# A change to a kernel

A Trainium2 kernel in raw Bass. Each change is traced through the code before it is run; then its result is given, and at the end why.

## The inputs

From the reference program:

~~~python
kernel_name = 'mk_conv_attn_hybrid_d2_conv_nhwc256_r4_432037'
~~~

The reference program's inputs, by name, type and shape:

~~~text
x: float32 [4, 16, 16, 64]
L0_conv_offset_w: float32 [3, 3, 64, 27]
L0_conv_offset_b: float32 [1, 1, 1, 27]
L0_conv_dcn_weight: float32 [64, 64, 3, 3]
L1_attn_w_qkv: float32 [768, 64]
L1_attn_w_out: float32 [64, 256]
L1_attn_b_out: float32 [64]
L1_attn_w1: float32 [256, 64]
L1_attn_wv: float32 [256, 64]
L1_attn_w2: float32 [64, 256]
L1_attn_ln1_g: float32 [64]
L1_attn_ln1_b: float32 [64]
L1_attn_ln2_g: float32 [64]
L1_attn_ln2_b: float32 [64]
L1_ffn_U_i: float32 [64, 64]
L1_ffn_V_i: float32 [64, 64]
L1_ffn_b_i: float32 [64]
L1_ffn_U_f: float32 [64, 64]
L1_ffn_V_f: float32 [64, 64]
L1_ffn_b_f: float32 [64]
L1_ffn_U_c: float32 [64, 64]
L1_ffn_V_c: float32 [64, 64]
L1_ffn_b_c: float32 [64]
L1_ffn_U_o: float32 [64, 64]
L1_ffn_V_o: float32 [64, 64]
L1_ffn_b_o: float32 [64]
~~~

## The kernel

This version passes the check below. Parts that the changes do not touch are left out, as marked.

~~~python
from contextlib import ExitStack
import numpy as np
import concourse.bass as bass
from concourse import mybir
F32 = mybir.dt.float32
BF16 = mybir.dt.bfloat16
ALU = mybir.AluOpType
ACT = mybir.ActivationFunctionType
AX = mybir.AxisListType
P = 128
B, SIDE, C = 4, 16, 64
N = SIDE * SIDE
TAPS = 9
OFFS = 3 * TAPS
OFFS2 = 2 * OFFS
ZC = TAPS * C // 2
HALVES = N // P
NHEADS, HD = 8, 32
HG = NHEADS * HD // P
HPG = NHEADS // HG
DFF = 256
FT = DFF // P
TT = 32
NT = N // TT
STEPS = TT
HC = C // 2
RING = 2 * STEPS
HATS_AT = 3
DISTANCES_AT = 1
SOONER = 3
OM_TILE = 32
BATCH = 3
TOKENS_AT = (4, 7, 10)
CHANNELS_AT = (5, 8, 11)
KEYS_AT = (6, 9)
VALUES_AT = (6, 9)
SLOTS = 2 * BATCH
TURNS = 3
SOON = 2
UNIT_RING = 4
FIRST = -9
EXP_SHIFT = 20.0
HEADS = (11, 19)
FIRST_TILE_FROM = 18
RESIDUALS = 16
PROJECT = 18
SUMMED = 21
WIDEN = 20
GELU = 20
PROJECTED = 19
GATED = 22
PRODUCT = 23
NARROW = 24
NARROWED = 26
STATS = (21, 26, 28)
AGGR = (22, 26, 29)
CENTRED = (24, 27)
SCALED = (25, 28, 30)
CELL_INPUT = 30
CELL_READY = 31
LEAD = 32
OUT_LAG = 2
GN_EPS = LN_EPS = 1e-5
COLS_LOAD = 5632
COLS_GROUPS = 2560
NS_STEP = 780
NS_FILL = 54
MOST = 3 * 512
COLS_EARLY = 512
NS_SCORES, NS_TURN, NS_WEIGH, NS_QUERIES = 570, 300, 320, 580
NS_PROJECT, NS_WIDEN, NS_NARROW, NS_INPUT, NS_PRELOAD, NS_STATES = 430, 545, 420, 140, 600, 210
K_ID, K_PAIR = 0, P
K_BASE = K_PAIR + P
K_GRID = K_BASE + HALVES * TAPS * 2
K_SUM = K_GRID + SIDE
K_END = K_SUM + OFFS2
CW_OW, CW_OB = 0, TAPS * OM_TILE
CW_END = CW_OB + 1
AW_QKV, AW_OUT, AW_W1, AW_WV = 0, 768, 768 + HG * C, 768 + HG * C + DFF
AW_W2 = AW_WV + DFF
AW_BO = AW_W2 + FT * C
AW_END = AW_BO + 1
LW_V, LW_U, LW_END = 0, 3 * C, 6 * C
VEC_BO, VEC_G1, VEC_B1, VEC_G2, VEC_B2 = range(5)
def hybrid_kernel(nc, x_fm2, x_fm, conv_w, dcn_w, attn_w, lstm_w, vecs, consts, out):
    ctx = ExitStack()
    with ctx:
        def sb(name, shape, dt=F32):
            return ctx.enter_context(nc.sbuf_tensor(name, shape, dt))
        def bank(name):
            return ctx.enter_context(nc.psum_tensor(name, [P, 512], F32))
        def sem(name):
            return ctx.enter_context(nc.semaphore(name))
        X2 = sb("X2", [P, 2, N])
        X = sb("X", [C, B, N])
        CW = sb("CW", [P, CW_END])
        DW = sb("DW", [P, TAPS * C])
        AW = sb("AW", [P, AW_END])
        LW = sb("LW", [C + 1, LW_END])
        VEC = sb("VEC", [P, 5, C])
        K = sb("K", [P, K_END])
# ... lines 102 to 105 left out
        OW = CW[:, CW_OW:CW_OB].rearrange("p (t o) -> p t o", t=TAPS)
        OB = CW[:, CW_OB:CW_OB + 1]
# ... lines 108 to 114 left out
        XN = sb("XN", [P, 2, SIDE + 2, SIDE + 2])
        XC = sb("XC", [P, 2, N])
        OM = sb("OM", [P, 2, N])
        POS = sb("POS", [P, 2, HALVES, 2, 2 * TAPS])
        MK = sb("MK", [P, 2, HALVES, 2, TAPS])
        HAT = sb("HAT", [P, B, HALVES, TAPS, 2, SIDE])
        A = sb("A", [P, SLOTS, HALVES, N])
        AT = sb("AT", [P, SLOTS, 2, HALVES, P])
        Z = sb("Z", [P, 2, B, TAPS, C])
        T0F = sb("T0F", [C, B, N])
        T0 = sb("T0", [P, NT, C])
        st0 = sb("st0", [P, B, HALVES, 9])
        mv0 = sb("mv0", [P, B, HALVES, 2])
        rs0 = sb("rs0", [P, B, HALVES])
        T0T = sb("T0T", [P, B, HALVES, C])
        YT = sb("YT", [P, B, HALVES, 2, C])
        Y = sb("Y", [P, NT, C])
        YB = sb("YB", [P, NT, C])
        TB = sb("TB", [P, NT, C])
        YF = sb("YF", [P, B, N])
        KF = sb("KF", [P, HG, B, N])
        V = sb("V", [P, B, HALVES, NHEADS * HD])
        QS = sb("QS", [P, HG, B, TT])
        nmax = sb("nmax", [P, UNIT_RING])
        rinv = sb("rinv", [P, UNIT_RING])
        E = sb("E", [P, UNIT_RING, N])
        ET = sb("ET", [P, UNIT_RING, HALVES, P])
        O = sb("O", [P, HG, TT, B])
        AY = sb("AY", [P, P])
        R1 = sb("R1", [P, C])
        R2 = sb("R2", [P, C])
        X1 = sb("X1", [P, C])
        GE = sb("GE", [P, FT, P])
        FF = sb("FF", [P, FT, P])
        st = sb("st", [P, 3, 9])
        mv = sb("mv", [P, 3, 2])
        rs = sb("rs", [P, 3, 1])
        half_neg = sb("half_neg", [P, NT])
        T1 = sb("T1", [P, NT, C])
        LN3 = sb("LN3", [P, C])
        XT = sb("XT", [C + 1, NT, TT, B])
        VW = sb("VW", [P, 3, C])
        UW = sb("UW", [C + 1, 3, C])
        H = sb("H", [P, RING, B])
        SU = sb("SU", [C, B, 3])
        TO = sb("TO", [C, B])
        OUT = sb("OUT", [P, 2, C])
        FB = sb("FB", [P, 512], BF16)
        banks = [bank(f"bank{i}") for i in range(8)]
        b_misc, b_om, b_omt = banks[0], (banks[1], banks[7]), (banks[2], banks[6])
        b_z = [(banks[i], banks[j]) for i, j in ((3, 4), (5, 6), (0, 1), (3, 4), (5, 3), (6, 7), (5, 3), (6, 7))]
        b_at = [banks[2], banks[0], banks[1]]
        b_cv = banks[4:6]
        b_x, b_y, b_k = banks[3], banks[6], banks[7]
        b_c0, b_c1, b_cs, b_s0, b_s1, b_et, b_pv, b_t = banks
        b_cell = [b_c0, b_c1]
        b_s = [b_s0, b_s1]
        b_s_first = [b_s1, b_c1, b_et, b_s1, b_c1, b_s0, b_pv, b_t]
        b_et_first, b_pv_first, b_pv_last = b_cs, b_c0, b_et
        b_et_last = {5: b_s1, 6: b_c1, 7: b_s0}
        CS = b_cs[C:P, 0:3 * B].rearrange("p (b q) -> p b q", q=3)
        TC = b_cs[C:P, 3 * B:4 * B]
        GT = b_cs[0:C, 0:3 * B].rearrange("p (b q) -> p b q", q=3)
        ld_x, ld_x1, ld_cw, ld_dw, ld_aw, ld_lw, ld_k, ld_v, zeroed, fb_zero, cs_zero = (sem(n) for n in (
            "ld_x", "ld_x1", "ld_cw", "ld_dw", "ld_aw", "ld_lw", "ld_k", "ld_v", "zeroed", "fb_zero", "cs_zero"))
        eps_set = sem("eps_set")
        v_link = sem("v_link")
        gn_sent, gn_avg, gn_var, gn_rs, xn_done, xc_done = (sem(n) for n in (
            "gn_sent", "gn_avg", "gn_var", "gn_rs", "xn_done", "xc_done"))
        om_mm, om_sb, omt_done, mask_act, pos_done, dist, hat_abs, hat_act = (sem(n) for n in (
            "om_mm", "om_sb", "omt_done", "mask_act", "pos_done", "dist", "hat_abs", "hat_act"))
        z_mm, z_sb, a_done, at_mm, at_sb, cv_mm, t0f_done = (sem(n) for n in (
            "z_mm", "z_sb", "a_done", "at_mm", "at_sb", "cv_mm", "t0f_done"))
        t0_mm, t0_sb, ln0_st, ln0_mv, ln0_rs, y_done, yt_mm, yf_done = (sem(n) for n in (
            "t0_mm", "t0_sb", "ln0_st", "ln0_mv", "ln0_rs", "y_done", "yt_mm", "yf_done"))
        t0_moved, y_moved, e_first = sem("t0_moved"), sem("y_moved"), sem("e_first")
        k_mm, k_sb, v_mm, v_sb, yb_done = (sem(n) for n in ("k_mm", "k_sb", "v_mm", "v_sb", "yb_done"))
        q_mm, q_done, s_mm, s_max, e_done, e_inv, e_norm, et_mm, et_sb, pv_mm, o_done = (sem(n) for n in (
            "q_mm", "q_done", "s_mm", "s_max", "e_done", "e_inv", "e_norm", "et_mm", "et_sb", "pv_mm", "o_done"))
        yf_mm, o_early = sem("yf_mm"), sem("o_early")
        y_mm, r_done, ay_done, h_mm, ge_done, ff_done, ff_mm, t_mv, t_rs, t1_done, ln3_done, xt_mm, xt_done = (
            sem(n) for n in ("y_mm", "r_done", "ay_done", "h_mm", "ge_done", "ff_done", "ff_mm", "t_mv",
                             "t_rs", "t1_done", "ln3_done", "xt_mm", "xt_done"))
        centred, x1_done = sem("centred"), sem("x1_done")
        s_neg, gated = sem("s_neg"), sem("gated")
        st_done = sem("st_done")
        lw_done, ig_mm, o_mm, gates, o_gate, u_done, cell, tanh_c, h_done = (sem(n) for n in (
            "lw_done", "ig_mm", "o_mm", "gates", "o_gate", "u_done", "cell", "tanh_c", "h_done"))
        out_mm, out_add, stored = (sem(n) for n in ("out_mm", "out_add", "stored"))
        block = ctx.enter_context(nc.Block())
        GROUPS = [(b, k) for b in range(B) for k in range(TAPS)]
        UNITS = [(hg, b) for hg in range(HG) for b in range(B)]
        NU = len(UNITS)
        LAST = NT * STEPS
        def start(m):
            return m * STEPS - LEAD
        def at(g):
            return [(m, g - start(m)) for m in range(NT) if (FIRST if m else FIRST_TILE_FROM) <= g - start(m) < LEAD]
        def leaving(g):
            m, o = divmod(g - OUT_LAG, STEPS)
            return m - 1 if o == 0 and 1 <= m <= NT else None
        SCORES_AT = [-3] + [2 * u - 1 for u in range(1, NU)]
        EXP_AT = [2 * u for u in range(NU)]
        SUM_AT = [2 * u + 1 for u in range(NU)]
        TURN_AT = [2 * u + 2 for u in range(NU)]
        TURNED_AT = [2 * u + 3 for u in range(NU)]
        WEIGH_AT = [2 * u + 4 for u in range(NU)]
        def queries_at(m):
            return -6 if m == 1 else -9
        EVERY = range(start(0) + FIRST_TILE_FROM, LAST + OUT_LAG + 2)
        def unit(m, u):
            return UNITS[u] if m else (u % HG, u // HG)
        def score_bank(m, u):
            return b_s[u % 2] if m else b_s_first[u]
        def turned_bank(m, u):
            return (b_et if m else b_et_last.get(u, b_et_first))[:, 0:N]
        def sum_of(m, u):
            return score_bank(m, u)[:, N:N + 1]
        def normalised_on_pool(n):
            return n if n <= NU - 2 else max(NU, n) - 2
        def queries_ready(m):
            return B + m
        def gate_out(m, gate, rows, cols):
            half, place = ((0, 0), (0, P), (C, 0))[gate]
            return b_cell[m % 2][half + rows.start:half + rows.stop, place + cols.start:place + cols.stop]
# ... lines 240 to 260 left out
        def _(pool):
# ... lines 262 to 277 left out
            def first_root(b):
                pool.wait_ge(ln0_mv, b + 1)
                nc.gpsimd.tensor_tensor(rs0[:, b, :], mv0[:, b, :, 1], half_neg[:, 0:HALVES], ALU.pow).then_inc(ln0_rs, 1)
            def residuals(m):
                if m == 0:
                    pool.wait_ge(ld_v, 16)
                    pool.wait_ge(y_moved, 16 * B * P // TT)
                nc.gpsimd.tensor_tensor(YB[:, m, :], Y[:, m, :], VEC[:, VEC_BO, :], ALU.add).then_inc(yb_done, 1)
                if m == 0:
                    pool.wait_ge(t0_moved, 16 * B * P // TT)
                nc.gpsimd.tensor_tensor(TB[:, m, :], T0[:, m, :], VEC[:, VEC_B2, :], ALU.add).then_inc(yb_done, 1)
            def inverse_root(m, j):
                i = 3 * m + j + 1
                pool.wait_ge(t_mv, i)
                nc.gpsimd.tensor_tensor(rs[:, j, :], mv[:, j, 1:2], half_neg[:, 0:1], ALU.pow).then_inc(t_rs, 1)
            def normalised(m, u):
                i = NU * m + u
                pool.wait_ge(e_inv, i + 1)
                r = i % UNIT_RING
                nc.gpsimd.tensor_scalar(E[:, r, :], E[:, r, :], rinv[:, r:r + 1], 1.0, ALU.mult, ALU.mult
                                        ).then_inc(e_norm, 1)
# ... lines 299 to 303 left out
            for g in EVERY:
                for m, o in at(g):
                    if m > 0 and o == RESIDUALS:
                        residuals(m)
                    if m > 0 and o in SUM_AT:
                        normalised(m, SUM_AT.index(o))
                    if o in AGGR:
                        inverse_root(m, AGGR.index(o))
        @block.tensor
        def _(pe):
            def fill(cols, idle):
                while cols >= 128:
                    n = min(cols, 512)
                    nc.tensor.matmul(idle[:, 0:n], FB[:, 0:P], FB[:, 0:n], start=True, stop=True)
                    cols -= n
            pe.wait_ge(fb_zero, 1)
            fill(COLS_LOAD, banks[7])
            pe.wait_ge(ld_k, 16)
            pe.wait_ge(gn_sent, 2)
            nc.tensor.matmul(b_misc[:, 0:4], pair, gme[:].rearrange("p j s -> p (j s)"),
                             start=True, stop=True).then_inc(gn_avg, 1)
            fill(COLS_GROUPS, banks[7])
            pe.wait_ge(ld_cw, 16)
            def offsets(j):
                pe.wait_ge(xn_done, j + 1)
                for t in range(TAPS):
                    dy, dx = t // 3, t % 3
                    for h in range(2):
                        r = slice(C * h, C * (h + 1))
                        q = OM_TILE * (2 * h + t % 2)
                        mm = nc.tensor.matmul(b_om[j][q:q + OM_TILE, 0:N].rearrange("p (y x) -> p y x", y=SIDE),
                                              OW[r, t, :], XN[r, j, dy:dy + SIDE, dx:dx + SIDE],
                                              start=(t < 2), stop=(t >= TAPS - 2))
                mm.then_inc(om_mm, 1)
            def offsets_turned(j):
                pe.wait_ge(om_sb, j + 1)
                if j == 1:
                    pe.wait_ge(z_sb, 4)
                for h in range(HALVES):
                    mm = nc.tensor.matmul(b_omt[j][:, OFFS2 * h:OFFS2 * (h + 1)], OM[:, j, P * h:P * (h + 1)], partials,
                                          start=True, stop=True)
                mm.then_inc(omt_done, 1)
            def z(i):
                j, pt, m = i // 4, i // 2 % 2, i % 2
                if i == 3:
                    pe.wait_ge(z_sb, 2)
                elif i == 5:
                    pe.wait_ge(pos_done, 2)
                    pe.wait_ge(mask_act, 2)
                elif i >= 6:
                    pe.wait_ge(z_sb, 2 * (i - 1))
                for h in range(2):
                    r = slice(C * h, C * (h + 1))
                    nc.tensor.matmul(b_z[i][h][:, 0:ZC], XC[r, j, P * pt:P * (pt + 1)], DW[r, ZC * m:ZC * (m + 1)],
                                     start=True, stop=True).then_inc(z_mm, 1)
            offsets(0)
            pe.wait_ge(ld_dw, 16)
            pe.wait_ge(xc_done, 2)
            z(0)
            offsets_turned(0)
            for i in range(1, 4):
                z(i)
            offsets(1)
            def turn(g):
                pe.wait_ge(a_done, g + 1)
                if g == 0:
                    pe.wait_ge(pos_done, 1)
                    pe.wait_ge(mask_act, 1)
                elif g < TURNS:
                    pe.wait_ge(z_sb, 6)
                else:
                    pe.wait_ge(at_sb, g - TURNS + 1)
                for pt in range(2):
                    for h in range(HALVES):
                        q = 2 * pt + h
                        mm = nc.tensor.transpose(b_at[g % TURNS][:, P * q:P * (q + 1)],
                                                 A[:, g % SLOTS, h, P * pt:P * (pt + 1)], ident)
                mm.then_inc(at_mm, 1)
            def gather(g):
                b, k = GROUPS[g]
                pe.wait_ge(at_sb, g + 1)
                if k == 0:
                    pe.wait_ge(z_sb, (8, 14, 16, 16)[b])
                if k == 0 and b >= 2:
                    pe.wait_ge(t0f_done, 2 * (b - 1))
                for pt in range(2):
                    mm = nc.tensor.matmul(b_cv[b % 2][C * pt:C * (pt + 1), 0:N], Z[:, pt, b, k, :],
                                          AT[:, g % SLOTS, pt, :, :], start=(k == 0), stop=(k == TAPS - 1))
                mm.then_inc(cv_mm, 1)
            def tokens(b):
                pe.wait_ge(t0f_done, 2 * (b + 1))
                if b == 0:
                    pe.wait_ge(z_sb, 14)
                else:
                    pe.wait_ge(yf_done, b)
                for h in range(HALVES):
                    mm = nc.tensor.transpose(b_x[:, C * h:C * (h + 1)], T0F[:, b, P * h:P * (h + 1)], ident[0:C, 0:C])
                mm.then_inc(t0_mm, 1)
            def channels(b):
                pe.wait_ge(y_done, b + 1)
                for h in range(HALVES):
                    mm = nc.tensor.transpose(b_x[:, P * h:P * (h + 1)], YT[:, b, h, :, :].rearrange("p d c -> p (d c)"),
                                             ident)
                mm.then_inc(yt_mm, 1)
            def keys_queries(b):
                pe.wait_ge(ld_aw, 16)
                pe.wait_ge(yf_done, b + 1)
                if b == 0:
                    pe.wait_ge(z_sb, 4 * B)
                else:
                    pe.wait_ge(v_sb, 2 * b)
                for hg in range(HG):
                    r = slice(C * hg, C * (hg + 1))
                    nc.tensor.matmul((b_y, b_k)[hg][:, 0:N], AW[r, AW_QKV + 256 + P * hg:AW_QKV + 256 + P * (hg + 1)],
                                     YF[r, b, :], start=True, stop=True).then_inc(k_mm, 1)
                for hg in range(HG):
                    if b == B - 1:
                        mm = nc.tensor.matmul(b_x[:, TT * hg:TT * (hg + 1)], AW[0:C, AW_QKV + P * hg:AW_QKV + P * (hg + 1)],
                                              YF[0:C, b, 0:TT], start=True, stop=True)
                    else:
                        r = slice(C * hg, C * (hg + 1))
                        mm = nc.tensor.matmul((b_y, b_k)[hg][:, N:N + TT], AW[r, AW_QKV + P * hg:AW_QKV + P * (hg + 1)],
                                              YF[r, b, 0:TT], start=True, stop=True)
                mm.then_inc(q_mm, 1)
            def values(b):
                pe.wait_ge(k_sb, 2 * (b + 1))
                pe.wait_ge(q_done, b + 1)
                for h in range(HALVES):
                    r = slice(C * h, C * (h + 1))
                    mm = nc.tensor.matmul((b_y, b_k)[h][:, 0:256], YF[r, b, P * h:P * (h + 1)],
                                          AW[r, AW_QKV + 512:AW_QKV + 768], start=True, stop=True)
                mm.then_inc(v_mm, 1)
            def queries(m):
                pe.wait_ge(et_sb, NU * m)
                pe.wait_ge(r_done, 2 * m - 1)
                for hg in range(HG):
                    mm = nc.tensor.matmul(b_et[:, P * hg:P * (hg + 1)], AW[0:C, AW_QKV + P * hg:AW_QKV + P * (hg + 1)],
                                          YF[0:C, :, TT * m:TT * (m + 1)], start=True, stop=True)
                mm.then_inc(q_mm, 1)
            def scores(m, u):
                hg, b = unit(m, u)
                i = NU * m + u
                if m == 0:
                    pe.wait_ge(k_sb, 2 * (b + 1))
                    pe.wait_ge(q_done, b + 1)
                elif u == 0:
                    pe.wait_ge(q_done, queries_ready(m))
                if i == 0:
                    pe.wait_ge(t0f_done, 2 * (B - 1))
                elif i == 1:
                    pe.wait_ge(at_sb, len(GROUPS))
                elif i == 2:
                    pe.wait_ge(t0f_done, 2 * B)
                elif m == 0 and i <= 4:
                    pe.wait_ge(e_inv, i - 2)
                elif m == 0:
                    pe.wait_ge((q_done, v_sb, v_sb)[i - 5], (B, 2 * B, 2 * B)[i - 5])
                else:
                    pe.wait_ge(e_inv, i - 1)
                for h in range(HPG):
                    r = slice(HD * h, HD * (h + 1))
                    mm = nc.tensor.matmul(score_bank(m, u)[r, 0:N], QS[r, hg, b, :], KF[r, hg, b, :], start=True, stop=True)
                mm.then_inc(s_mm, 1)
            def turn_probs(m, u):
                i = NU * m + u
                if m >= 1 and u == 0:
                    pe.wait_ge(q_done, queries_ready(m))
                elif m == 0 and i >= 5:
                    pe.wait_ge(e_inv, i - 1)
                elif i >= 1:
                    pe.wait_ge(et_sb, i)
                if m == 0 and u >= NU - 2:
                    pe.wait_ge(e_first, u - (NU - 2) + 1)
                else:
                    pe.wait_ge(e_norm, normalised_on_pool(i + 1))
                for h in range(HALVES):
                    mm = nc.tensor.transpose(turned_bank(m, u)[:, P * h:P * (h + 1)],
                                             E[:, i % UNIT_RING, P * h:P * (h + 1)], ident)
                mm.then_inc(et_mm, 1)
            def weigh(m, u):
                hg, b = unit(m, u)
                i = NU * m + u
                pe.wait_ge(et_sb, i + 1)
                if m == 0:
                    pe.wait_ge(v_sb, 2 * (b + 1))
                if u == 0 and m >= 1:
                    pe.wait_ge(ff_done, m)
                if u == B and m >= 1:
                    pe.wait_ge(o_done, HG * m + 1)
                dst = b_pv if m else b_pv_last if b >= B // 2 else b_pv_first
                if m == 0 and u == NU // 2:
                    pe.wait_ge(e_inv, 3)
                for half in range(HALVES):
                    for h in range(HPG):
                        r = slice(HD * h, HD * (h + 1))
                        c = slice(P * hg + HD * h, P * hg + HD * (h + 1))
                        mm = nc.tensor.matmul(dst[r, P * hg + TT * b:P * hg + TT * (b + 1)],
                                              V[:, b, half, c], ET[:, i % UNIT_RING, half, TT * h:TT * (h + 1)],
                                              start=(half == 0), stop=(half == HALVES - 1), skip_group_check=True)
                mm.then_inc(pv_mm, 1)
            for j in range(len(GROUPS) // BATCH):
                for g in range(BATCH * j, BATCH * (j + 1)):
                    turn(g)
                if j in TOKENS_AT:
                    tokens(TOKENS_AT.index(j))
                if j in KEYS_AT:
                    keys_queries(KEYS_AT.index(j))
                if j == 1:
                    offsets_turned(1)
                if j >= 1:
                    for g in range(BATCH * (j - 1), BATCH * j):
                        gather(g)
                if 1 <= j <= 4:
                    z(3 + j)
                if j in CHANNELS_AT[:-1]:
                    channels(CHANNELS_AT.index(j))
                if j in VALUES_AT:
                    values(VALUES_AT.index(j))
            channels(2)
            for g in range(len(GROUPS) - BATCH, len(GROUPS)):
                gather(g)
            keys_queries(2)
            tokens(3)
            scores(0, 0)
            scores(0, 1)
            values(2)
            scores(0, 2)
            fill(COLS_EARLY, b_pv_first)
            channels(3)
            fill(COLS_EARLY, b_pv_first)
            keys_queries(3)
            turn_probs(0, 0)
            scores(0, 3)
            turn_probs(0, 1)
            weigh(0, 0)
            values(3)
            scores(0, 4)
            turn_probs(0, 2)
            weigh(0, 1)
            scores(0, 5)
            turn_probs(0, 3)
            weigh(0, 2)
            scores(0, 6)
            scores(0, 7)
            turn_probs(0, 4)
            weigh(0, 3)
            pe.wait_ge(e_inv, 5)
            fill(COLS_EARLY, b_et_last[6])
            turn_probs(0, 5)
            turn_probs(0, 6)
            weigh(0, 4)
            turn_probs(0, 7)
            weigh(0, 5)
            weigh(0, 6)
            weigh(0, 7)
            def project_turned(m, hg):
                pe.wait_ge(o_done, HG * m + hg + 1)
                if m == 0:
                    pe.wait_ge(o_early, 1)
                if hg == 0 and m >= 1:
                    pe.wait_ge(xt_done, m)
                if hg == 0 and m >= 2:
                    pe.wait_ge(out_add, m - 1)
                mm = nc.tensor.matmul(b_t[0:C, 0:P], AW[:, AW_OUT + C * hg:AW_OUT + C * (hg + 1)],
                                      O[:, hg, :, :].rearrange("p t b -> p (t b)"), start=(hg == 0), stop=(hg == HG - 1),
                                      skip_group_check=True)
                if hg == HG - 1:
                    mm.then_inc(yf_mm, 1)
            def project(m, hg):
                pe.wait_ge(o_done, HG * m + hg + 1)
                mm = nc.tensor.matmul(b_et[:, 0:C], O[:, hg, :, :].rearrange("p t b -> p (t b)"),
                                      AW[:, AW_OUT + C * hg:AW_OUT + C * (hg + 1)], start=(hg == 0), stop=(hg == HG - 1),
                                      skip_group_check=True)
                if hg == HG - 1:
                    mm.then_inc(y_mm, 1)
            def widen(m, part):
                dst = (b_t, b_pv)[part]
                pe.wait_ge(ay_done, m + 1)
                for j in range(FT):
                    w = AW_W1 + P * (FT * part + j)
                    mm = nc.tensor.matmul(dst[:, P * j:P * (j + 1)], AW[:, w:w + P], AY[:], start=True, stop=True)
                mm.then_inc(h_mm, 1)
            def narrow(m):
                pe.wait_ge(ff_done, m + 1)
                for j in range(FT):
                    mm = nc.tensor.matmul(b_t[:, 0:C], FF[:, j, :], AW[:, AW_W2 + C * j:AW_W2 + C * (j + 1)],
                                          start=(j == 0), stop=(j == FT - 1))
                mm.then_inc(ff_mm, 1)
            def turn_input(m):
                pe.wait_ge(ln3_done, m + 1)
                nc.tensor.transpose(b_t[0:C, 0:P], LN3[:], ident).then_inc(xt_mm, 1)
            def turn_states(m):
                pe.wait_ge(h_done, STEPS * (m + 1))
                pe.wait_ge(xt_done, min(m + 2, NT))
                r = slice(STEPS * (m % 2), STEPS * (m % 2) + STEPS)
                nc.tensor.transpose(b_t[:, 0:C], H[0:C, r, :].rearrange("p s b -> p (s b)"), ident[0:C, 0:C]
                                    ).then_inc(out_mm, 1)
            def preloaded(m, gate, steps, start):
                return nc.tensor.matmul(gate_out(m, gate, slice(0, C), slice(B * steps.start, B * steps.stop)),
                                        UW[:, gate, :], XT[:, m, steps, :].rearrange("p s b -> p (s b)"), start=start,
                                        stop=True, skip_group_check=True)
# ... lines 605 to 616 left out
            def preload_rest():
                pe.wait_ge(gates, 1)
                for gate in range(3):
                    if gate == 2:
                        pe.wait_ge(o_gate, 1)
                    preloaded(0, gate, slice(SOON, STEPS), False)
            def planned(g):
                ns = 0
                for m, o in at(g):
                    ns += NS_QUERIES * (o == queries_at(m)) + NS_SCORES * (o in SCORES_AT) + NS_WEIGH * (o in WEIGH_AT)
                    ns += NS_TURN * (o in TURN_AT) + NS_PROJECT * (o in (PROJECT, PROJECT + 1)) + NS_PROJECT // 2 * (o == PROJECT + 2)
                    ns += NS_WIDEN * (o in (WIDEN, WIDEN + 1)) + NS_NARROW * (o == NARROW)
                    ns += NS_INPUT * (o == CELL_INPUT) + NS_PRELOAD * (o == CELL_READY)
                return ns + NS_STATES * (leaving(g) is not None)
            def beside(g):
                for m, o in at(g):
# ... lines 633 to 638 left out
                    if m > 0 and o in SCORES_AT:
                        scores(m, SCORES_AT.index(o))
                    if m > 0 and o in WEIGH_AT:
                        weigh(m, WEIGH_AT.index(o))
                    if m > 0 and o in TURN_AT:
                        turn_probs(m, TURN_AT.index(o))
                    if o == PROJECT:
                        project_turned(m, 0)
# ... lines 647 to 659 left out
            def gate_sums(m, s, gate):
                for r in (slice(0, HC), slice(HC, C)):
                    mm = nc.tensor.matmul(gate_out(m, gate, r, slice(B * s, B * (s + 1))), VW[0:C, gate, r],
                                          H[0:C, (STEPS * m + s - 1) % RING, :], start=False, stop=True,
                                          skip_group_check=True)
                return mm
            for g in EVERY:
                if 0 <= g < LAST:
# ... lines 668 to 680 left out
                    fill(cols, idle)
                elif start(0) + PROJECT + 2 < g < start(0) + CELL_INPUT:
                    fill(COLS_EARLY if g < start(0) + NARROWED or g >= start(0) + CELL_INPUT - 2 else MOST, b_cell[1])
                beside(g)
        @block.scalar
        def _(act):
# ... lines 687 to 695 left out
            def z_out(i, h):
                j, pt, m = i // 4, i // 2 % 2, i % 2
                act.wait_ge(z_mm, 2 * i + h + 1)
                nc.scalar.copy(Z[:, pt, 2 * j + h, :, :].rearrange("p k f -> p (k f)")[:, ZC * m:ZC * (m + 1)],
                               b_z[i][h][:, 0:ZC]).then_inc(z_sb, 1)
            def masks(j):
                act.wait_ge(pos_done, j + 1)
                nc.scalar.activation(MK[:, j, :, :, :],
                                     b_omt[j][:, 0:HALVES * OFFS2].rearrange("p (h b o) -> p h b o", h=HALVES, b=2)
                                     [:, :, :, 2 * TAPS:OFFS], ACT.Tanh, scale=0.5).then_inc(mask_act, 1)
            def hats_abs(b, taps, n):
                v = HAT[:, b, :, taps, :, :].rearrange("p h k d v -> p h (k d v)")
                act.wait_ge(dist, n)
                nc.scalar.activation(v, v, ACT.Abs).then_inc(hat_abs, 1)
            def hats_relu(b, taps, n):
                v = HAT[:, b, :, taps, :, :].rearrange("p h k d v -> p h (k d v)")
                act.wait_ge(hat_abs, n)
                nc.scalar.activation(v, v, ACT.Relu, bias=1.0, scale=-1.0).then_inc(hat_act, 1)
# ... lines 714 to 719 left out
            z_out(1, 0)
            hats_abs(0, slice(0, SOONER), 1)
            hats_relu(0, slice(0, SOONER), 1)
            z_out(1, 1)
            hats_abs(0, slice(SOONER, TAPS), 2)
            hats_relu(0, slice(SOONER, TAPS), 2)
            for i in (2, 3):
                for h in range(2):
                    z_out(i, h)
            def tokens_out(b):
                act.wait_ge(t0_mm, b + 1)
                act.wait_ge(ln0_st, b + 1)
                nc.scalar.copy(T0T[:, b, :, :].rearrange("p h c -> p (h c)"), b_x[:, 0:P]).then_inc(t0_sb, 1)
            def channels_out(b):
                act.wait_ge(yt_mm, b + 1)
                nc.scalar.copy(YF[:, b, :], b_x[:, 0:N]).then_inc(yf_done, 1)
            def keys_out(b):
                for hg in range(HG if b < B - 1 else 1):
                    act.wait_ge(k_mm, 2 * b + hg + 1)
                    if hg == 0 and b < B - 1:
                        act.wait_ge(q_done, b + 1)
                    nc.scalar.copy(KF[:, hg, b, :], (b_y, b_k)[hg][:, 0:N]).then_inc(k_sb, 1)
            def values_out(b):
                act.wait_ge(v_mm, b + 1)
                for h in range(HALVES if b < B - 2 else 1):
                    nc.scalar.copy(V[:, b, h, :], (b_y, b_k)[h][:, 0:256]).then_inc(v_sb, 1)
            def exponents(m, u):
                i = NU * m + u
                act.wait_ge(s_max, i + 1)
                if i >= UNIT_RING:
                    act.wait_ge(et_mm, i - UNIT_RING + 1)
                r = i % UNIT_RING
                nc.scalar.activation(E[:, r, :], score_bank(m, u)[:, 0:N], ACT.Sigmoid, bias=nmax[:, r:r + 1],
                                     accum_out=sum_of(m, u)).then_inc(e_done, 1)
            def turned(m, u):
                i = NU * m + u
                act.wait_ge(et_mm, i + 1)
                if i >= UNIT_RING:
                    act.wait_ge(pv_mm, i - UNIT_RING + 1)
                nc.scalar.copy(ET[:, i % UNIT_RING, :, :].rearrange("p h q -> p (h q)"), turned_bank(m, u)
                               ).then_inc(et_sb, 1)
            for g, (b, k) in enumerate(GROUPS):
                if g == 4 * BATCH:
                    z_out(6, 0)
                    z_out(6, 1)
                if k == HATS_AT and 1 <= b < B - 1:
                    hats_abs(b + 1, slice(0, TAPS), b + 3)
                if k == HATS_AT + 2 and 1 <= b < B - 1:
                    hats_relu(b + 1, slice(0, TAPS), b + 3)
                act.wait_ge(at_mm, g + 1)
                if g >= SLOTS:
                    act.wait_ge(cv_mm, g - SLOTS + 1)
                nc.scalar.copy(AT[:, g % SLOTS, :, :, :].rearrange("p a h q -> p (a h q)"), b_at[g % TURNS][:]
                               ).then_inc(at_sb, 1)
                j = g // BATCH
                if j in (2, 3, 5) and g % BATCH < 2:
                    z_out(2 + j, g % BATCH)
                if g == 2 * BATCH - 1:
                    hats_abs(1, slice(0, TAPS), 3)
                    hats_relu(1, slice(0, TAPS), 3)
                    masks(1)
                if g % BATCH == BATCH - 1:
                    if j in TOKENS_AT:
                        tokens_out(TOKENS_AT.index(j))
                    if j in CHANNELS_AT:
                        channels_out(CHANNELS_AT.index(j))
                    if j in KEYS_AT:
                        keys_out(KEYS_AT.index(j))
                    if j in VALUES_AT:
                        values_out(VALUES_AT.index(j))
            keys_out(2)
            tokens_out(3)
            exponents(0, 0)
            exponents(0, 1)
            values_out(2)
            channels_out(3)
            keys_out(3)
            exponents(0, 2)
            turned(0, 0)
            turned(0, 1)
            exponents(0, 3)
            values_out(3)
            turned(0, 2)
            exponents(0, 4)
            turned(0, 3)
            for u in range(5, NU):
                exponents(0, u)
            for u in range(4, NU):
                turned(0, u)
            def queries_out(m):
                act.wait_ge(q_mm, B + m)
                act.wait_ge(s_mm, NU * m)
                nc.scalar.mul(QS[:].rearrange("p g b t -> p (g b t)"), b_et[:, 0:2 * P], HD ** -0.5).then_inc(q_done, 1)
            def gelu(m):
                act.wait_ge(h_mm, 2 * m + 1)
                ge = GE[:].rearrange("p j q -> p (j q)")
                nc.scalar.activation(ge, b_t[:, 0:FT * P], ACT.Erf, scale=2 ** -0.5).then_inc(ge_done, 1)
            act.wait_ge(zeroed, 7)
            for g in EVERY:
                if 0 <= g < LAST:
                    m, s = divmod(g, STEPS)
                    act.wait_ge(ig_mm, g + 1)
                    nc.scalar.activation(GT[:, :, 1:3].rearrange("p b g -> p g b"),
                                         b_cell[m % 2][0:C, 0:2 * P].rearrange("p (g s b) -> p g s b", g=2, b=B)[:, :, s, :],
                                         ACT.Tanh).then_inc(gates, 1)
                    act.wait_ge(o_mm, g + 1)
                    nc.scalar.activation(TO[:], gate_out(m, 2, slice(0, C), slice(B * s, B * (s + 1))), ACT.Tanh
                                         ).then_inc(o_gate, 1)
                    act.wait_ge(cell, g + 1)
                    nc.scalar.activation(TC, CS[:, :, 2], ACT.Tanh, scale=0.5).then_inc(tanh_c, 1)
                for m, o in at(g):
                    if m > 0 and o == queries_at(m) + 1:
                        queries_out(m)
                    if m > 0 and o in EXP_AT:
                        exponents(m, EXP_AT.index(o))
                    if m > 0 and o in TURNED_AT:
                        turned(m, TURNED_AT.index(o))
                    if o == PROJECTED:
                        act.wait_ge(yf_mm, m + 1)
                        nc.scalar.activation(AY[0:C, :], b_t[0:C, 0:P], ACT.Identity, bias=AW[0:C, AW_BO:AW_BO + 1]
# ... lines 840 to 843 left out
        def _(dve):
            def link(ins, n=[0]):
                n[0] += 1
                ins.then_inc(v_link, 1)
                dve.wait_ge(v_link, n[0])
# ... lines 849 to 875 left out
            def offsets_out():
                dve.wait_ge(ld_cw, 16)
                dve.wait_ge(om_mm, 2)
                nc.vector.tensor_scalar(OM[:, 1, :], b_om[1][:, 0:N], OB, None, ALU.add).then_inc(om_sb, 1)
            def positions(j):
                dve.wait_ge(omt_done, j + 1)
                src = b_omt[j][:, 0:HALVES * OFFS2].rearrange("p (h b o) -> p h b o", h=HALVES, b=2)[:, :, :, 0:2 * TAPS]
                nc.vector.tensor_tensor(POS[:, j, :, :, :], src, base[:, :, None, :].to_broadcast([P, HALVES, 2, 2 * TAPS]),
                                        ALU.add).then_inc(pos_done, 1)
                dve.wait_ge(pos_done, j + 1)
                pos = POS[:, j, :, :, :].rearrange("p h b o -> p (h b o)")
                link(nc.vector.tensor_scalar(pos, pos, 0.0, float(SIDE + 1), ALU.max, ALU.min))
            def mask_scaled(j):
                dve.wait_ge(mask_act, j + 1)
                mk = MK[:, j, :, :, :].rearrange("p h b k -> p (h b k)")
                link(nc.vector.tensor_scalar(mk, mk, 0.5, 0.5, ALU.mult, ALU.add))
            def distances(b, taps):
                pos = POS[:, b // 2, :, b % 2, 2 * taps.start:2 * taps.stop]
                to = [P, HALVES, 2 * (taps.stop - taps.start), SIDE]
                nc.vector.tensor_tensor(HAT[:, b, :, taps, :, :].rearrange("p h k d v -> p h (k d) v"),
                                        pos[:, :, :, None].to_broadcast(to),
                                        grid[:, None, None, :].to_broadcast(to), ALU.subtract).then_inc(dist, 1)
            def masked(b, taps, n):
                dve.wait_ge(hat_act, n)
                v = HAT[:, b, :, taps, 0, :]
                m = MK[:, b // 2, :, b % 2, taps]
                link(nc.vector.tensor_tensor(v, v, m[:, :, :, None].to_broadcast([P, HALVES, taps.stop - taps.start, SIDE]),
                                             ALU.mult))
            def sampled(b):
                dve.wait_ge(cv_mm, TAPS * (b + 1))
                if b == 0:
                    dve.wait_ge(ld_x1, 16)
                low, high = (b_cv[b % 2][C * i:C * (i + 1), 0:N] for i in range(2))
                nc.vector.tensor_tensor(T0F[:, b, :], low, X[:, b, :], ALU.add).then_inc(t0f_done, 1)
                dve.wait_ge(t0f_done, 2 * b + 1)
                nc.vector.tensor_tensor(T0F[:, b, :], high, T0F[:, b, :], ALU.add).then_inc(t0f_done, 1)
            def token_stats(b):
                dve.wait_ge(t0_mm, b + 1)
                for h in range(HALVES):
                    ins = nc.vector.bn_stats(st0[:, b, h, 0:6], b_x[:, C * h:C * (h + 1)])
                ins.then_inc(ln0_st, 1)
                dve.wait_ge(ln0_st, b + 1)
                for h in range(HALVES):
                    ins = nc.vector.bn_aggr(mv0[:, b, h, :], st0[:, b, h, :])
                ins.then_inc(ln0_mv, 1)
            def token_norm(b):
                dve.wait_ge(ln0_rs, b + 1)
                dve.wait_ge(t0_sb, b + 1)
                for h in range(HALVES):
                    ins = nc.vector.tensor_scalar(YT[:, b, h, :, :], T0T[:, b, h, None, :].to_broadcast([P, 2, C]),
                                                  mv0[:, b, h, 0:1], rs0[:, b, h:h + 1], ALU.subtract, ALU.mult)
                ins.then_inc(y_done, 1)
            def first_queries(b):
                dve.wait_ge(q_mm, b + 1)
                if b == B - 1:
                    ins = nc.vector.tensor_scalar(QS[:, :, b, :], b_x[:, 0:HG * TT].rearrange("p (g t) -> p g t", g=HG),
                                                  HD ** -0.5, None, ALU.mult)
                else:
                    for hg in range(HG):
                        ins = nc.vector.tensor_scalar(QS[:, hg, b, :], (b_y, b_k)[hg][:, N:N + TT], HD ** -0.5, None,
                                                      ALU.mult)
                ins.then_inc(q_done, 1)
            def last_keys():
                dve.wait_ge(k_mm, 2 * B)
                nc.vector.tensor_copy(KF[:, 1, B - 1, :], b_k[:, 0:N]).then_inc(k_sb, 1)
            def second_values(b):
                dve.wait_ge(v_mm, b + 1)
                nc.vector.tensor_copy(V[:, b, 1, :], b_k[:, 0:256]).then_inc(v_sb, 1)
            def largest(m, u):
                i = NU * m + u
                dve.wait_ge(s_mm, i + 1)
                r = i % UNIT_RING
                nc.vector.tensor_reduce(nmax[:, r:r + 1], score_bank(m, u)[:, 0:N], AX.X, ALU.max, negate=True
                                        ).then_inc(s_neg, 1)
            def shifted(m, u):
                i = NU * m + u
                dve.wait_ge(s_neg, i + 1)
                r = i % UNIT_RING
                nc.vector.tensor_scalar(nmax[:, r:r + 1], nmax[:, r:r + 1], EXP_SHIFT, None, ALU.subtract
                                        ).then_inc(s_max, 1)
            def inverse_sum(m, u):
                i = NU * m + u
                dve.wait_ge(e_done, i + 1)
                if i >= UNIT_RING:
                    dve.wait_ge(e_norm, normalised_on_pool(i - UNIT_RING + 1))
                r = i % UNIT_RING
                nc.vector.reciprocal(rinv[:, r:r + 1], sum_of(m, u)).then_inc(e_inv, 1)
            def normalised(u):
                dve.wait_ge(e_inv, u + 1)
                r = u % UNIT_RING
                nc.vector.tensor_scalar(E[:, r, :], E[:, r, :], rinv[:, r:r + 1], None, ALU.mult).then_inc(e_first, 1)
            positions(0)
            distances(0, slice(0, SOONER))
            distances(0, slice(SOONER, TAPS))
            mask_scaled(0)
            for g, (b, k) in enumerate(GROUPS):
                if k == 0:
                    masked(b, slice(0, TAPS if b else SOONER), b + 2 if b else 1)
                elif g == SOONER - 1:
                    masked(b, slice(SOONER, TAPS), 2)
                if g == SOONER:
                    distances(1, slice(0, TAPS))
                elif g == SOONER + 1:
                    offsets_out()
                elif g == 2 * SOONER:
                    positions(1)
                elif g == TAPS:
                    mask_scaled(1)
                elif k == DISTANCES_AT and 1 <= b < B - 1:
                    distances(b + 1, slice(0, TAPS))
                if g >= SLOTS:
                    dve.wait_ge(at_mm, g - SLOTS + 1)
                sh = [P, HALVES, SIDE, SIDE]
                nc.vector.tensor_tensor(A[:, g % SLOTS, :, :].rearrange("p h (y x) -> p h y x", y=SIDE),
                                        HAT[:, b, :, k, 0, :, None].to_broadcast(sh),
                                        HAT[:, b, :, k, 1, None, :].to_broadcast(sh), ALU.mult).then_inc(a_done, 1)
                j, last = divmod(g, BATCH)
                if last == BATCH - 1 and j - 1 in KEYS_AT:
                    first_queries(KEYS_AT.index(j - 1))
                if last == BATCH - 1 and j in TOKENS_AT:
                    sampled(TOKENS_AT.index(j))
                if last == 1 and j in CHANNELS_AT:
                    token_stats(CHANNELS_AT.index(j))
                if last == 0 and j - 2 in TOKENS_AT:
                    token_norm(TOKENS_AT.index(j - 2))
            def heads_of(images, src, units):
                dve.wait_ge(pv_mm, units)
                return nc.vector.tensor_copy(O[:, :, :, images],
                                             src[:, 0:HG * P].rearrange("p (g b t) -> p g t b", g=HG, b=B)[:, :, :, images])
            token_norm(2)
            sampled(3)
            first_queries(2)
            token_stats(3)
            largest(0, 0)
            shifted(0, 0)
            largest(0, 1)
            shifted(0, 1)
            token_norm(3)
            second_values(2)
            inverse_sum(0, 0)
            inverse_sum(0, 1)
            largest(0, 2)
            shifted(0, 2)
            last_keys()
            first_queries(3)
            inverse_sum(0, 2)
            largest(0, 3)
            shifted(0, 3)
            second_values(3)
            inverse_sum(0, 3)
            for u in range(4, NU):
                largest(0, u)
                shifted(0, u)
                if u >= 5:
                    inverse_sum(0, u - 1)
            normalised(6)
            inverse_sum(0, 7)
            normalised(7)
            heads_of(slice(0, B // 2), b_pv_first, NU // 2).then_inc(o_early, 1)
            heads_of(slice(B // 2, B), b_pv_last, NU).then_inc(o_done, HG)
            def heads_out(m, hg):
                dve.wait_ge(pv_mm, NU * m + B * (hg + 1))
                dve.wait_ge(y_mm, m)
                nc.vector.tensor_copy(O[:, hg, :, :].rearrange("p t b -> p b t"),
                                      b_pv[:, P * hg:P * (hg + 1)].rearrange("p (b t) -> p b t", b=B)).then_inc(o_done, 1)
            def norm_stats(m, j, src):
                nc.vector.bn_stats(st[:, j, 0:6], src).then_inc(st_done, 1)
            def norm_aggr(m, j):
                dve.wait_ge(st_done, 3 * m + j + 1)
                nc.vector.bn_aggr(mv[:, j, :], st[:, j, :]).then_inc(t_mv, 1)
            def norm_apply(m, j, dst, src):
                dve.wait_ge(t_rs, 3 * m + j + 1)
                return nc.vector.tensor_scalar(dst, src, mv[:, j, 0:1], rs[:, j, :], ALU.subtract, ALU.mult)
            def centre(m, j, r, gain):
                dve.wait_ge(t_mv, 3 * m + j + 1)
                nc.vector.scalar_tensor_tensor(out=r, in0=r, scalar=mv[:, j, 0:1], in1=VEC[:, gain, :],
                                               op0=ALU.subtract, op1=ALU.mult).then_inc(centred, 1)
            def scale(m, j, dst, r, bias):
                dve.wait_ge(centred, 2 * m + j + 1)
                dve.wait_ge(t_rs, 3 * m + j + 1)
                return nc.vector.scalar_tensor_tensor(out=dst, in0=r, scalar=rs[:, j, :], in1=bias,
                                                      op0=ALU.mult, op1=ALU.add)
            def beside_gates(g):
                for m, o in at(g):
# ... lines 1060 to 1063 left out
                    if m > 0 and o in EXP_AT:
                        largest(m, EXP_AT.index(o))
                    if m > 0 and o in HEADS:
                        heads_out(m, HEADS.index(o))
                    if o == SUMMED:
                        dve.wait_ge(y_mm, m + 1)
# ... lines 1070 to 1115 left out
            def beside_tanh(g):
                for m, o in at(g):
                    if m > 0 and o in SUM_AT:
                        inverse_sum(m, SUM_AT.index(o))
                    if m > 0 and o in EXP_AT:
                        shifted(m, EXP_AT.index(o))
                    if o == STATS[0]:
                        dve.wait_ge(r_done, 2 * m + 1)
# ... lines 1124 to 1207 left out
def kernel(**inputs):
# ... lines 1209 to 1212 left out
    args = [nc.dram_tensor(f"in_{n}", a.shape, F32, kind="ExternalInput").ap() for n, a in arrays.items()]
    out = nc.dram_tensor("out_0_dram", (NT, P, C), F32, kind="ExternalOutput").ap()
# ... lines 1215 to 1219 left out
~~~

## The check

Each version is built for the chip and then run in the instruction-level simulator with its race detector on. The run must end, and the outputs must be finite and agree with the reference within bounds. A version can fail by a data race, a semaphore race, a deadlock, NaN or inf, wrong values, a read of memory that it has not written, or a refusal by the build. The simulator fills memory that was never written with NaN and refuses most reads of bytes that still belong to an earlier tile. The race detector takes semaphore waits and drains, with what follows from them, as order. Queue order serves between TensorE's matmuls and transposes, except in the row-tile case below; on another engine it does not order a compute instruction's write after an earlier compute instruction's read, whatever the distance. It also counts as data races, when nothing orders them, two engines on one PSUM bank and 32-partition quadrant, reads included; two matmuls from different row tiles of one tiling mode into one bank and quadrant; and two Pool instructions in which different Q7 cores both read or both write the same 16 partitions, the cores being counted from each operand's start partition. A wait on an engine's compute instruction covers its earlier compute instructions. Most reads of SBUF or PSUM bytes last written under another tensor's name are refused, padding included.

## Change 1, to the kernel above

~~~diff
--- before.py
+++ after.py
@@ -29,11 +29,11 @@
 DISTANCES_AT = 1
 SOONER = 3
 OM_TILE = 32
-BATCH = 3
-TOKENS_AT = (4, 7, 10)
-CHANNELS_AT = (5, 8, 11)
-KEYS_AT = (6, 9)
-VALUES_AT = (6, 9)
+BATCH = 4
+TOKENS_AT = (4, 6, 8)
+CHANNELS_AT = (5, 7)
+KEYS_AT = (5, 7)
+VALUES_AT = (6, 8)
 SLOTS = 2 * BATCH
 TURNS = 3
 SOON = 2
@@ -162,7 +162,7 @@
         FB = sb("FB", [P, 512], BF16)
         banks = [bank(f"bank{i}") for i in range(8)]
         b_misc, b_om, b_omt = banks[0], (banks[1], banks[7]), (banks[2], banks[6])
-        b_z = [(banks[i], banks[j]) for i, j in ((3, 4), (5, 6), (0, 1), (3, 4), (5, 3), (6, 7), (5, 3), (6, 7))]
+        b_z = [(banks[i], banks[j]) for i, j in ((3, 4), (5, 6), (0, 1), (3, 4), (5, 3), (6, 7), (7, 3), (6, 7))]
         b_at = [banks[2], banks[0], banks[1]]
         b_cv = banks[4:6]
         b_x, b_y, b_k = banks[3], banks[6], banks[7]
@@ -351,7 +351,7 @@
                     pe.wait_ge(pos_done, 2)
                     pe.wait_ge(mask_act, 2)
                 elif i >= 6:
-                    pe.wait_ge(z_sb, 2 * (i - 1))
+                    pe.wait_ge(z_sb, 2 * i)
                 for h in range(2):
                     r = slice(C * h, C * (h + 1))
                     nc.tensor.matmul(b_z[i][h][:, 0:ZC], XC[r, j, P * pt:P * (pt + 1)], DW[r, ZC * m:ZC * (m + 1)],
@@ -383,7 +383,7 @@
                 b, k = GROUPS[g]
                 pe.wait_ge(at_sb, g + 1)
                 if k == 0:
-                    pe.wait_ge(z_sb, (8, 14, 16, 16)[b])
+                    pe.wait_ge(z_sb, (8, 10, 16, 16)[b])
                 if k == 0 and b >= 2:
                     pe.wait_ge(t0f_done, 2 * (b - 1))
                 for pt in range(2):
@@ -506,19 +506,19 @@
                     turn(g)
                 if j in TOKENS_AT:
                     tokens(TOKENS_AT.index(j))
-                if j in KEYS_AT:
-                    keys_queries(KEYS_AT.index(j))
+                if j in CHANNELS_AT:
+                    channels(CHANNELS_AT.index(j))
+                if j in VALUES_AT:
+                    values(VALUES_AT.index(j))
                 if j == 1:
                     offsets_turned(1)
                 if j >= 1:
                     for g in range(BATCH * (j - 1), BATCH * j):
                         gather(g)
+                if j in KEYS_AT:
+                    keys_queries(KEYS_AT.index(j))
                 if 1 <= j <= 4:
                     z(3 + j)
-                if j in CHANNELS_AT[:-1]:
-                    channels(CHANNELS_AT.index(j))
-                if j in VALUES_AT:
-                    values(VALUES_AT.index(j))
             channels(2)
             for g in range(len(GROUPS) - BATCH, len(GROUPS)):
                 gather(g)
@@ -774,9 +774,10 @@
                 j = g // BATCH
                 if j in (2, 3, 5) and g % BATCH < 2:
                     z_out(2 + j, g % BATCH)
-                if g == 2 * BATCH - 1:
+                if g == BATCH:
                     hats_abs(1, slice(0, TAPS), 3)
                     hats_relu(1, slice(0, TAPS), 3)
+                if g == 2 * BATCH - 1:
                     masks(1)
                 if g % BATCH == BATCH - 1:
                     if j in TOKENS_AT:
@@ -787,6 +788,7 @@
                         keys_out(KEYS_AT.index(j))
                     if j in VALUES_AT:
                         values_out(VALUES_AT.index(j))
+            channels_out(2)
             keys_out(2)
             tokens_out(3)
             exponents(0, 0)
@@ -977,9 +979,9 @@
                     distances(1, slice(0, TAPS))
                 elif g == SOONER + 1:
                     offsets_out()
-                elif g == 2 * SOONER:
+                elif g == 2 * BATCH:
                     positions(1)
-                elif g == TAPS:
+                elif g == 3 * BATCH:
                     mask_scaled(1)
                 elif k == DISTANCES_AT and 1 <= b < B - 1:
                     distances(b + 1, slice(0, TAPS))
@@ -990,18 +992,21 @@
                                         HAT[:, b, :, k, 0, :, None].to_broadcast(sh),
                                         HAT[:, b, :, k, 1, None, :].to_broadcast(sh), ALU.mult).then_inc(a_done, 1)
                 j, last = divmod(g, BATCH)
-                if last == BATCH - 1 and j - 1 in KEYS_AT:
-                    first_queries(KEYS_AT.index(j - 1))
-                if last == BATCH - 1 and j in TOKENS_AT:
-                    sampled(TOKENS_AT.index(j))
-                if last == 1 and j in CHANNELS_AT:
-                    token_stats(CHANNELS_AT.index(j))
-                if last == 0 and j - 2 in TOKENS_AT:
+                if last == 2 and j - 1 in TOKENS_AT:
+                    sampled(TOKENS_AT.index(j - 1))
+                if last == 2 and j - 2 in TOKENS_AT:
+                    token_stats(TOKENS_AT.index(j - 2))
+                if last == 3 and j - 2 in TOKENS_AT:
                     token_norm(TOKENS_AT.index(j - 2))
+                if last == 3 and j - 2 in KEYS_AT:
+                    first_queries(KEYS_AT.index(j - 2))
             def heads_of(images, src, units):
                 dve.wait_ge(pv_mm, units)
                 return nc.vector.tensor_copy(O[:, :, :, images],
                                              src[:, 0:HG * P].rearrange("p (g b t) -> p g t b", g=HG, b=B)[:, :, :, images])
+            sampled(2)
+            first_queries(1)
+            token_stats(2)
             token_norm(2)
             sampled(3)
             first_queries(2)
~~~

### Trace

1. Hunks in order.
- Constants: BATCH 3→4, so SLOTS = 8 (A and AT grow) and there are 36/4 = 9 batches, j = 0..8. TOKENS_AT (4,6,8), CHANNELS_AT (5,7), KEYS_AT (5,7), VALUES_AT (6,8).
- b_z[6]: banks (5,3)→(7,3).
- z(i), i ≥ 6: z_sb wait 2(i−1)→2i.
- gather: z_sb wait for b = 1, 14→10.
- PE batch order: turns, tokens, channels, values, offsets_turned, gathers, keys_queries, z.
- ScalarE: hats of image 1 at g = 4; masks(1) at g = 7; channels_out(2) added after the loop.
- VectorE: positions(1) at g = 8, mask_scaled(1) at g = 12; sampled, token_stats, token_norm, first_queries moved; three calls added after the loop.

2. Build. A is [128, 8, 2, 256] fp32, 16 KiB per partition against 12 KiB; AT likewise; growth 8 KiB. Some allocations are left out, so the total cannot be formed. No new operand form appears.

3. PE program, start. Batch j turns groups 4j..4j+3 and gathers 4(j−1)..4j−1.
- j=0: turn 0–3. j=1: turn 4–7, offsets_turned(1), gather 0–3, z(4).
- j=2: turn 8–11, gather 4–7, z(5). j=3: turn 12–15, gather 8–11, z(6).
- j=4: turn 16–19, tokens(0), gather 12–15, z(7).
- j=5: turn 20–23, channels(0), gathers 16–19, keys_queries(0).

4. ScalarE order of z_out. Before the loop z_out 0..3 bring z_sb to 8 (lines 714–719 are left out; gather's first wait of 8 agrees). In the loop, `j in (2, 3, 5) and g % BATCH < 2` gives z_out(4) after g = 8, 9, z_out(5) after g = 12, 13, z_out(7) after g = 20, 21; `g == 4 * BATCH` gives z_out(6) before g = 16. So z_sb is 10 after g = 9, 12 after g = 13, 14 before g = 16, 16 after g = 21.

5. Do batches 0–3 advance? turn(g) needs a_done g+1 and at_sb g−2. VectorE g = 3 issues distances(1), dist 3, which ScalarE's hats at g = 4 await. offsets_out at g = 4 gives om_sb 2 for offsets_turned(1). masks(1) after g = 7 waits pos_done 2; positions(1) comes at VectorE g = 8 and waits omt_done 2, which PE posts after turn(7); turn(7) needs at_sb 5 only. No cycle. z(4) runs at the end of j=1, z_out(4) follows at g = 8, 9. z(5) waits pos_done 2 and mask_act 2, both met. z(6) waits z_sb 12, reached after g = 13, which needs only turn(13). All four batches advance.

6. gather(9), b = 1, k = 0, now waits z_sb 10. It reads Z[:, pt, 1], written by z_out(0..3, 1), covered by 8. It writes b_cv[1] = bank 5, last read by z_out(4, 0), the ninth increment. 10 covers it, and b_z[6] no longer lands in bank 5. Closed by that wait.

7. VectorE order around image 2. At g = 10, k == DISTANCES_AT, b = 1: distances(2) reads POS[:,1], written and linked at g = 8. mask_scaled(1) at g = 12 precedes masked(2) at g = 18. At g = 19, distances(3). hats for image 2 at ScalarE g = 12, 14 wait dist 4, posted at g = 10. Counts agree.

8. tokens(0). `if j in TOKENS_AT: tokens(...)` puts it in PE batch 4, after turn(19), before gathers 12–15 and before any turn of batch 5. It begins `pe.wait_ge(t0f_done, 2 * (b + 1))`, so t0f_done ≥ 2. Who increments t0f_done? Only sampled(b), twice each.

9. Where is sampled(0) issued now? `if last == 2 and j - 1 in TOKENS_AT`: j − 1 = 4 gives j = 5, last = 2, g = 22. It follows the A product of g = 22 in VectorE's program. Before that product stands `if g >= SLOTS: dve.wait_ge(at_mm, g - SLOTS + 1)`: for g = 22, at_mm ≥ 15. PE has issued turns 0–19, so at_mm reaches 20; the suspicion that VectorE stalls on a batch-5 turn does not hold. Slot check: g = 20, 21, 22 use slots 4, 5, 6, last read by turns 12, 13, 14, covered by waits 13, 14, 15. masked(2) at g = 18 waits hat_act 4, posted at ScalarE g = 14. sampled(0) waits cv_mm 9; gather(8) ran in batch 3. So sampled(0) runs and t0f_done reaches 2.

10. tokens(0) also waits z_sb 14. z_out(6) stands before ScalarE g = 16 and needs z_mm 14, posted by z(6) at the end of batch 3. Met. It writes b_x = bank 3, columns 0:128; z_out(6,1) read bank 3, covered by 14. tokens(0) runs; t0_mm = 1.

11. ScalarE after g = 19 (j = 4, last of batch): tokens_out(0) waits t0_mm 1 and `act.wait_ge(ln0_st, b + 1)`. ln0_st comes from token_stats(0): `last == 2 and j - 2 in TOKENS_AT` gives j = 6, g = 26. VectorE at g = 26 waits at_mm 19, met by turn(18). g = 23..25 wait 16..18. The elif chain has nothing blocking there. So token_stats(0) runs, reading b_x columns 0:128 after t0_mm 1. No cycle here either.

12. What does PE do to bank 3 meanwhile? After tokens(0): gathers 12–15 (bank 5; at_sb 13..16, met), then z(7). b_z[7] = (6, 7); bank 3 is untouched. z(7) waits z_sb 14, covering z_out(6,0) on bank 7 and z_out(5). Closed.

13. Batch 5: turn(20) needs a_done 21 and at_sb 18; turn(21) at_sb 19; turn(22) at_sb 20, all posted before tokens_out(0); turn(23) at_sb 21 needs ScalarE past tokens_out(0), which step 11 frees. At g = 27, VectorE: masked(3) waits hat_act 5, from hats_relu(3) at ScalarE g = 23 (k = 5, b = 2). ScalarE reaches g = 23 after the AT copy of g = 22 and z_out(7) at g = 20, 21; AT copy g = 22 waits cv_mm 15, met. hats_relu(3) stands at the head of iteration 23, so hat_act 5 arrives. Then wait at_mm 20, A product 27, token_norm(0) (ln0_rs 1 from Pool, t0_sb 1): y_done 1. channels(0) runs; it overwrites b_x after t0_sb and the stats, both behind y_done.

14. Still at g = 27: `last == 3 and j - 2 in KEYS_AT`: j − 2 = 4, not in (5,7). first_queries(0) needs j = 7, g = 31. PE batch 5 continues: gathers 16–19; gather(18) waits z_sb 16 and t0f_done 2, met. gather(19) needs at_sb 20. keys_queries(0) waits yf_done 1; ScalarE after g = 23 does channels_out(0), then keys_out(0), which waits k_mm 1 and `q_done ≥ 1` for hg = 0. q_done 1 comes from first_queries(0) at g = 31.

15. Can VectorE reach g = 31? g = 28 waits at_mm 21, g = 29 22, g = 30 23, g = 31 24: turns to 23 are done. At g = 30 (j = 7, last = 2): j − 1 = 6, sampled(1) waits cv_mm 18; gathers to 19 give 20. j − 2 = 5 is not a token batch. g = 31: first_queries(0) waits q_mm 1, met. q_done 1; ScalarE goes on.

16. Batch 6: turns 24–27; tokens(1) waits t0f_done 4, yf_done 1, met; values(0) waits k_sb 2, q_done 1. ScalarE after g = 27: tokens_out(1) waits ln0_st 2: token_stats(1) at j = 8, g = 34, which waits at_mm 27, met. values_out(0). token_norm(1) at g = 35, at_mm 28, met. first_queries(1) after the loop, behind sampled(2), which waits cv_mm 27.

17. Batch 7: turns 28–31, channels(1), gathers 24–27 (cv_mm 28; gather(27) waits t0f_done 4), keys_queries(1) (yf_done 2, v_sb 2). sampled(2) overwrites nothing shared; first_queries(1) frees keys_out(1). Batch 8: tokens(2) (t0f_done 6, yf_done 2), values(1). token_stats(2), tokens_out(2), token_norm(2), channels(2), channels_out(2), gathers 32–35, keys_queries(2) chain as counted.

18. Bank races. sampled(2) reads bank 4 while gather(27)+ writes bank 5. gather(18) overwrites bank 4 after t0f_done 2. keys_queries(0) writes banks 6, 7 after z_sb 16. first_queries reads banks 6, 7 before keys_out, which waits q_done; q_mm covers the earlier key matmuls. keys_out hg = 1 follows that wait. tokens(b) follows yf_done b. AT slot g is rewritten after cv_mm g−7; gather(g−8) lies a batch earlier. b_at reuse waits at_sb g−2. offsets_turned(1) writes bank 6 after z_sb 4; z(5) waits both readers. z(4) writes banks 5, 3 after gather(0)'s z_sb 8. z(6) writes bank 7 after z_sb 12, bank 3 after z_out(4,1).

19. Weighing. Every wait traced is met and no unordered bank pair appears. The open item is SBUF growth of 8 KiB with an unformed total. The riskiest new access is z(6) into bank 7, closed by `pe.wait_ge(z_sb, 2 * i)`. The forecast is a pass.

Verdict before the run: it passes the check (chance of passing: 77 in 100).

### Result

The version passed the check. It also gave the right result on a Trainium2 chip.

## Why change 1 passed

A near version deadlocked:

~~~text
DeadlockException: Deadlock detected!
simulate(): machine quiescent with 57 timeline(s) still parked — deadlock:
  core 0 I-141: parked on SemWait { wait: SyncWait { sync_type: semaphore, id: 137, ant_name: Some("ln0_mv"), wait_mode: sem_ge_imm, wait_value: Some(1), wait_reg: None }, receive_overhead_ns: 35 }
  core 0 I-4656: parked on SemWait { wait: SyncWait { sync_type: semaphore, id: 127, ant_name: Some("z_mm"), wait_mode: sem_ge_imm, wait_value: Some(13), wait_reg: None }, receive_overhead_ns: 8 }
[cut]
~~~

From that version to this one:

~~~diff
--- before.py
+++ after.py
@@ -384,5 +384,5 @@
                 pe.wait_ge(at_sb, g + 1)
                 if k == 0:
-                    pe.wait_ge(z_sb, (8, 14, 16, 16)[b])
+                    pe.wait_ge(z_sb, (8, 10, 16, 16)[b])
                 if k == 0 and b >= 2:
                     pe.wait_ge(t0f_done, 2 * (b - 1))
~~~

The tightest place is the wait in `gather` for b = 1, now `pe.wait_ge(z_sb, (8, 10, 16, 16)[b])`. The rule comes from the code: an engine cannot pass a wait on a count that depends on one of its own later instructions.

With `BATCH = 4`, gather(9) falls in TensorE batch 3, ahead of z(6), which ends that batch. In the near version it waits for z_sb 14. Increments 13 and 14 come from z_out(6, 0) and z_out(6, 1), and z_out(6, 0) waits `z_mm` ≥ 2·6+0+1 = 13, which only z(6) posts. That closes the cycle.

The message shows I-4656 parked on `z_mm` 13, the value of z_out(6, 0). I-141 on `ln0_mv` 1 is likely first_root(0), stuck downstream. TensorE's own wait is cut from the message; the 14 is the only line in which the two versions differ, and TensorE cannot pass it.

In the original kernel the 14 was safe: with `BATCH = 3`, z(6) ran in batch 3 and gather(9) in batch 4. A count of at least 13 was needed there because `b_z[6]` used bank 5, which is `b_cv[1]`, and z_out(6, 0) read it.

The change moves `b_z[6]` to (7, 3), so bank 5's last reader is z_out(4, 0), increment 9, and image 1's Z is complete at 8. The value 10 covers both and needs no z later than z(4), from batch 1; ScalarE posts it after its copy for g = 9, whose turn lies in batch 2.

The trace in hindsight. The forecast was right. Steps 4 and 6 decided it: z_sb reaches 10 after g = 9 and covers bank 5. Step 6 tested only ordering and missed that 14 would deadlock; step 19 ranked z(6) as riskiest instead.

Step 5 is false twice. "turn(7) needs at_sb 5 only": it also waits a_done 8. "needs only turn(13)": ScalarE's g = 13 also waits cv_mm 6, and z_out(5, 1) waits z_mm 12. All are met earlier, so the conclusion stands. Step 5's rule of at_sb g−2 also holds only from g = 3: turn(0) waits pos_done 1 and mask_act 1, and turns 1 and 2 wait z_sb 6. Step 7 is wrong about g = 14: hats_relu waits hat_abs 4, and only hats_abs at g = 12 waits dist 4.

Step 4's count of 8 rested on left-out lines, step 13's ln0_rs on an unprinted first_root call. The pass settles step 2's doubt about 8 KiB more SBUF.

To carry over. When a batch size or issue order changes in a raw Bass kernel with literal wait values, place each such wait in the new order and check both that it covers the last reader of the bank and that the count does not depend, directly or through another engine's waits, on an instruction that comes later on the waiting engine's own queue.
